# A change to a kernel

A Trainium2 kernel in Tile for eight cores. Each change is traced through the code before it is run; then its result is given, and at the end why.

## The inputs

From the reference program:

~~~python
kernel_name = 'mk_adaln_d1_jaxref_r8_e79170'
~~~

The reference program's inputs, by name, type and shape, before any split over the cores:

~~~text
L0_attn_x: bfloat16 [16, 256, 128]
L0_attn_h_filter: bfloat16 [4, 128]
L0_attn_g_filter: bfloat16 [4, 128]
L0_attn_h_synth: bfloat16 [4, 128]
L0_attn_g_synth: bfloat16 [4, 128]
L0_attn_norm_gamma: bfloat16 [128]
L0_attn_norm_beta: bfloat16 [128]
L0_ffn_ln1_w: bfloat16 [4, 128]
L0_ffn_ln2_w: bfloat16 [4, 128]
L0_ffn_wq: bfloat16 [4, 128, 1024]
L0_ffn_wk: bfloat16 [4, 128, 256]
L0_ffn_wv: bfloat16 [4, 128, 256]
L0_ffn_wo: bfloat16 [4, 1024, 128]
L0_ffn_wr: bfloat16 [4, 128, 8]
L0_ffn_wg: bfloat16 [4, 8, 128, 256]
L0_ffn_wu: bfloat16 [4, 8, 128, 256]
L0_ffn_wd: bfloat16 [4, 8, 256, 128]
L0_c: bfloat16 [16, 128]
L0_wmod: bfloat16 [128, 768]
~~~

## The kernel

This version passes the check below. Parts that the changes do not touch are left out, as marked.

~~~python
import heapq
import numpy as np
import concourse.bass as bass
import concourse.tile as tile
from concourse import mybir
DT = mybir.dt
F32, BF, F16 = DT.float32, DT.bfloat16, DT.float16
AF = mybir.ActivationFunctionType
OP = mybir.AluOpType
AX = mybir.AxisListType
PSUM = bass.MemoryType.PSUM
L, NB, S, C = 4, 2, 256, 128
# ... lines 13 to 15 left out
NPR, NQR, NP, NHD, NSG = 3, 3, 2, 4, 2
# ... lines 17 to 23 left out
        self.name, self.eng, self.dur, self.deps, self.fn = name, eng, dur, [d for d in deps if d is not None], fn
        self.take, self.give, self.table, self.bias = take, give, table, bias
        self.succ, self.end, self.start, self.ready, self.prio = [], None, None, 0.0, 0.0
class Plan:
# ... lines 28 to 30 left out
    def add(self, name, eng, dur, deps=(), fn=None, take=(), give=(), table=None, bias=0.0):
        t = Task(name, eng, dur, deps, fn, take, give, table, bias)
        t.idx = len(self.tasks)
        self.tasks.append(t)
        return t
    def run(self):
# ... lines 37 to 55 left out
        while left:
# ... lines 57 to 69 left out
            for e in sorted(engs):
# ... lines 71 to 104 left out
                for s in t.succ:
                    s.npred -= 1
                    lat = self.SLAT if s.eng == e else self.XLAT
                    s.ready = max(s.ready, t.end + lat)
                    if not s.npred:
                        pend[s.eng].append(s)
# ... lines 111 to 113 left out
def hi(ap_tile_slice):
    n = ap_tile_slice.shape[-1]
    return ap_tile_slice.bitcast(BF)[..., 1 : 2 * n : 2]
def kernel(tc, ins, outs):
    nc = tc.nc
    out = outs[0]
    V, A, G, T = nc.vector, nc.scalar, nc.gpsimd, nc.tensor
# ... lines 121 to 132 left out
    consts = np.concatenate([rope_np, onehot.reshape(128, 128), sel.reshape(128, 512)], 1).astype(np.float32)
    NCONST = consts.shape[1]
    cdram = nc.inline_tensor(consts, name="consts_tab")
    with (
        tc.tile_pool(name="const", bufs=1) as cp,
        tc.tile_pool(name="wts", bufs=1) as wp,
        tc.tile_pool(name="act", bufs=2) as ap_,
# ... lines 140 to 168 stand in the diff
        G.affine_select(out=blk_t[:], in_=blk_t[:], pattern=[[8, 16], [0, 8]], compare_op=OP.is_ge, fill=0.0, base=7, channel_multiplier=-1)
        blkm = blk_t[:].rearrange("p a b -> p (a b)")
        ct = cp.tile([128, NCONST], F32, name="ct")
        nc.sync.dma_start(out=ct[:], in_=cdram[:, :])
        rope3 = ct[:, 0:768].rearrange("p (h q) -> p h q", h=3)
        rope = [rope3[:, 1:3], rope3[:, 0:2]]
        oneh = ct[:, 768:896].rearrange("p (t c) -> p t c", t=4)
        selm = ct[:, 896:1408].rearrange("p (t c) -> p t c", t=4)
        onesb = cp.tile([128, 1], BF, name="onesb")
# ... lines 178 to 180 left out
        shift = cp.tile([128, 1], F32, name="shift")
        V.memset(shift[:], -SHIFT)
# ... lines 183 to 186 left out
        def load_weights(l):
            d = {}
            d["q"] = wp.tile([128, 1024], BF, name="wq", bufs=2)
            d["k"] = wp.tile([128, 256], BF, name="wk", bufs=2)
            d["v"] = wp.tile([128, 256], BF, name="wv", bufs=2)
            d["o"] = wp.tile([128, 4, 2, 128], BF, name="wo", bufs=2)
            d["rb"] = wp.tile([128, NE], BF, name="wrb", bufs=2)
            d["g"] = wp.tile([128, NE, 256], BF, name="wg", bufs=2)
            d["u"] = wp.tile([128, NE, 256], BF, name="wu", bufs=2)
            d["d"] = wp.tile([128, NE, 2, 128], BF, name="wd", bufs=2)
            qs = ins["L0_ffn_wq"][l].rearrange("p (j t two f) -> p t two j f", j=4, t=4, two=2, f=32)
            qd = d["q"][:].rearrange("p (t two j f) -> p t two j f", j=4, t=4, two=2, f=32)
            ks = ins["L0_ffn_wk"][l].rearrange("p (j two f) -> p two j f", j=4, two=2, f=32)
# ... lines 200 to 204 left out
            nc.sync.dma_start(out=d["v"][:], in_=ins["L0_ffn_wv"][l])
            wo_v = ins["L0_ffn_wo"][l].rearrange("(jj r t d) n -> r d t jj n", jj=2, r=2, t=4, d=64)
# ... lines 207 to 209 left out
            nc.sync.dma_start(out=d["rb"][:], in_=ins["L0_ffn_wr"][l])
            nc.sync.dma_start(out=d["g"][:], in_=ins["L0_ffn_wg"][l].rearrange("e h f -> h e f"))
            nc.sync.dma_start(out=d["u"][:], in_=ins["L0_ffn_wu"][l].rearrange("e h f -> h e f"))
            nc.sync.dma_start(out=d["d"][:], in_=ins["L0_ffn_wd"][l].rearrange("e (ff p) n -> p e ff n", p=128))
# ... lines 214 to 216 left out
        def pbank(shape, dt=F32, name="pp"):
            return ps.tile(shape, dt, name=name, tag="pp", bufs=2, offset=8192)
        ENG = mybir.EngineType
        X, Xin = [None, None], [None, None]
        def sub_hi(eng, dst, src):
            eng.tensor_tensor(dst, src, hi(src), OP.subtract)
# ... lines 223 to 236 stand in the diff
                n = len(tiles)
# ... lines 238 to 274 stand in the diff
            V.tensor_scalar(ca1[:], mod[:, 1:5:3, :], 1.0, None, OP.add)
            sa = mod[:, 0:4:3, :]
            def from_tok(p):
                return p[:, 0:S].rearrange("c (t p) -> c p t", t=2)
            def pairs(d):
                return d.rearrange("c (p t) -> c p t", t=2)
            V.tensor_scalar(pairs(h0[:, 0, 1 : S + 1]), from_tok(px[:, 0]), ca1[:, 0, 0:1], sa[:, 0, 0:1], OP.mult, OP.add)
            A.activation(pairs(h0[:, 1, 1 : S + 1]), from_tok(px[:, 1]), AF.Identity, scale=ca1[:, 0, 1:2], bias=sa[:, 0, 1:2])
            def tap(src, k, n):
                return src[:, :, k : k + n : 2][:, :, : n // 2]
            def analysis(src, n, filt, dst):
                V.tensor_scalar(dst, tap(src, 0, n), filt[:, 0:1], None, OP.mult)
# ... lines 287 to 297 stand in the diff
            gsg = cp.tile([128, 2, 2], F32, name="gsg")
            gab = cp.tile([128, 2, 2], F32, name="gab")
            mg = mod[:, 2:6:3, :]
            v6 = cp.tile([128, 3, 2], F32, name="v6")
# ... lines 302 to 308 stand in the diff
                V.tensor_scalar(gab[:], gab[:], 0.25, None, OP.max)
                V.scalar_tensor_tensor(gab[:], gsg[:], -1.0, gab[:], OP.add, OP.mult)
                G.tensor_scalar(v6[:, 0, :], gab[:, 0, :], gam, None, OP.mult)
                G.tensor_scalar(v6[:, 1, :], gab[:, 0, :], bet, None, OP.mult)
                G.tensor_copy(v6[:, 2, :], gab[:, 1, :])
                G.tensor_copy(v6h[:], v6[:].rearrange("p a b -> p (a b)"))
                G.tensor_tensor(v6l[:], v6[:].rearrange("p a b -> p (a b)"), v6h[:], OP.subtract)
            def rows_b():
                for k in range(3):
                    pr_ = pbank([128, 2, 128])
                    for b in range(NB):
                        for n, v_ in enumerate((v6h, v6l)):
                            T.matmul(pr_[:, b, :], lhsT=v_[:, 2 * k + b : 2 * k + b + 1].to_broadcast([128, 128]), rhs=idb[:], start=n == 0, stop=n == 1)
                    A.activation(rows[:, k], pr_[:], AF.Copy)
                for b in range(NB):
                    G.tensor_tensor(xg[:, b], xt[:, b], rows[:, 1, b : b + 1, :].to_broadcast([128, 2, 128]), OP.add)
            qn = cp.tile([128, NB, 64], F32, name="qn")
# ... lines 326 to 331 stand in the diff
            rows_a()
            V.scalar_tensor_tensor(qn[:], l2[:], 0.0, qn[:], OP.max, OP.add)
            ptq = scbank()
            T.transpose(ptq[:, 0, 0:128], l2[:].rearrange("p b n -> p (b n)"), idf)
# ... lines 336 to 352 stand in the diff
                bs = slice(64 * b, 64 * b + 64)
                T.matmul(pkv[:], lhsT=kvT[bs, 1, :], rhs=kvT[bs, 0, :], start=True, stop=True)
                V.tensor_tensor(kvm[:, b, 0, :], pkv[:], blkm, OP.mult)
            pnd = scbank()
# ... lines 357 to 369 stand in the diff
                        V.tensor_scalar(o_, a_, f_, None, OP.mult)
                    elif par not in seen and init != "acc":
                        V.scalar_tensor_tensor(o_, a_, f_, init[:, b, par : 2 * n : 2], OP.mult, OP.add)
                    else:
                        V.scalar_tensor_tensor(o_, a_, f_, o_, OP.mult, OP.add)
                    seen.add(par)
            both = slice(0, NB)
            low1v = low1[:, :, 1:129]
            den = cp.tile([128, 128], F32, name="den")
            synth(h2, 64, gs, 1, low1v, both, "zero")
            V.tensor_scalar(den[:], pnd[:, 0, 128:256], 1e-6, None, OP.add)
            V.reciprocal(den[:], den[:])
            V.tensor_tensor(low2[:, :, 1:65], pnd[:, 0, 0:128].rearrange("p (b n) -> p b n", b=NB), den[:].rearrange("p (b n) -> p b n", b=NB), OP.mult)
            synth(low2, 64, hs, 0, low1v, both, "acc")
            rows_b()
            x2 = cp.tile([128, NB, 2, 128], F32, name="x2")
            mvb, rsb = {}, {}
            pyt, pxx = [None] * 2, [None] * 2
            tt_ = [ap_.tile([128, 2, 128], F32, name=f"tn{b}", tag=f"rsum{b}", bufs=1) for b in range(NB)]
# ... lines 389 to 396 stand in the diff
                        T.transpose(self.src[:, t_, :], y[:, self.b, t_ : S : 2], idf)
                def stats(self, k):
                    self.mv = cp.tile([128, 2, 2], F32, name=f"mv{self.b}{k}")
                    self.rs = cp.tile([128, 2], F32, name=f"rs{self.b}{k}")
                    st = ap_.tile([128, 2, 6], F32, name="bst2")
                    for t_ in range(2):
                        V.bn_stats(st[:, t_, :], self.src[:, t_, :])
                    for t_ in range(2):
                        V.bn_aggr(self.mv[:, t_, :], st[:, t_, :])
                    V.tensor_scalar(self.rs[:], self.mv[:, :, 1], 1e-5, None, OP.add)
                def pw(self):
                    G.tensor_tensor(self.rs[:], self.rs[:], mhalf[:, 0:2], OP.pow)
                def scale(self):
                    for t_ in range(2):
                        V.tensor_scalar(tt_[self.b][:, t_, :], self.src[:, t_, :], self.mv[:, t_, 0:1], self.rs[:, t_ : t_ + 1], OP.subtract, OP.mult)
                def res(self):
                    b = self.b
                    V.tensor_tensor(x2[:, b], tt_[b][:], rows[:, 0, b : b + 1, :].to_broadcast([128, 2, 128]), OP.mult)
                    V.tensor_tensor(x2[:, b], x2[:, b], xg[:, b], OP.add)
                    self.src = x2[:, b]
                def xtr(self):
                    self.px = pbank([128, S])
                    for t_ in range(2):
                        T.transpose(self.px[:, t_ * 128 : t_ * 128 + 128], tt_[self.b][:, t_, :], idf)
                def xin(self):
                    b = self.b
                    X[b] = Xin[b] = cp.tile([128, S], F32, name=f"xin{b}")
# ... lines 424 to 430 stand in the diff
                    t = add("sc0", "V", 0.5, [t], self.scale, give=pp1)
                    t = add("res", "V", 0.75, [t], self.res)
                    t = add("st1", "V", 0.9, [t], lambda: self.stats(1))
                    t = add("pw1", "G", 0.6, [t], self.pw)
                    t = add("sc1", "V", 0.4, [t], self.scale)
                    t = add("xtr", "P", 0.45, [t], self.xtr, take=pp1)
                    return add("xin", "A", 0.45, [t], self.xin, give=pp1)
        class Norm:
            def __init__(self, l, b, kind, gain):
                self.key, self.gain = f"{kind}{b}", gain[:, l : l + 1]
            def tile(self, name, shape, dt=F32, bufs=1):
                return ap_.tile(shape, dt, name=f"{name}{self.key}", bufs=bufs)
            def sq(self):
                self.x = X[self.b]
                self.sq_ = self.tile("sq", [128, S])
                A.activation(self.sq_[:], self.x[:], AF.Square)
            def sql(self):
                self.sql_ = self.tile("sql", [128, S], BF)
                sub_hi(V, self.sql_[:], self.sq_[:])
            def pst(self):
                self.pst_ = pbank([128, 2])
                for i in range(2):
                    sl = slice(i * 128, (i + 1) * 128)
                    T.matmul(self.pst_[:, i : i + 1], lhsT=hi(self.sq_[:])[:, sl], rhs=onesb[:], start=True, stop=False)
                    T.matmul(self.pst_[:, i : i + 1], lhsT=self.sql_[:, sl], rhs=onesb[:], start=False, stop=True)
            def ms(self):
                self.ms_ = self.tile("ms", [128, 2])
                V.tensor_scalar(self.ms_[:], self.pst_[:], 1e-5, None, OP.add)
            def pw(self):
                G.tensor_tensor(self.ms_[:], self.ms_[:], mhalf[:, 0:2], OP.pow)
                self.rb_ = self.tile("rb", [128, 2], BF)
                self.rl_ = self.tile("rl", [128, 2], F16)
                G.tensor_copy(self.rb_[:], self.ms_[:])
                G.tensor_tensor(self.rl_[:], self.ms_[:], self.rb_[:], OP.subtract)
# ... lines 465 to 484 left out
        class Attn(Norm):
# ... lines 486 to 491 left out
            def proj(self, i):
                wsel = self.wk if i < 0 else self.wq[:, i]
                p = self.pq[i] = pbank([128, 2, S])
                for two in range(2):
                    T.matmul(p[:, two, :], lhsT=wsel[:, two, :], rhs=hi(self.h[:]), start=True, stop=False)
                    T.matmul(p[:, two, :], lhsT=wsel[:, two, :], rhs=self.hl[:], start=False, stop=True)
            def rope_mul(self, i):
                pr = self.pr[i] = ap_.tile([128, 2, 2, S], F32, name="pr", bufs=NPR)
                for a in range(2):
                    V.tensor_tensor(pr[:, a], self.pq[i][:], rope[a], OP.mult)
            def rope_add(self, i):
                pr = self.pr[i]
                r = ap_.tile([128, 2, S], F32, name=f"kr{self.b}" if i < 0 else f"qr{self.b}", bufs=1 if i < 0 else NQR)
                G.tensor_tensor(r[:], pr[:, :, 0, :], pr[:, :, 1, :], OP.add)
# ... lines 506 to 509 left out
            def v(self):
                self.pv = pbank([128, 2, 256])
                for kt in range(2):
                    sl = slice(kt * 128, (kt + 1) * 128)
                    T.matmul(self.pv[:, kt, :], lhsT=hi(self.h[:])[:, sl], rhs=self.w["v"][:], start=True, stop=False)
                    T.matmul(self.pv[:, kt, :], lhsT=self.hl[:, sl], rhs=self.w["v"][:], start=False, stop=True)
            def vcopy(self):
                self.vt = ap_.tile([128, 2, 4, 64], F32, name=f"vt{self.b}", bufs=1)
                A.activation(self.vt[:].rearrange("p k j d -> p k (j d)"), self.pv[:], AF.Copy)
            def row_max(self, t):
                qr, kr = self.qr[t], self.kr
                nm = ap_.tile([128, S], F32, name="nm", bufs=1)
                self.ones = ap_.tile([128, 128], F32, name="ones", bufs=1)
                V.memset(self.ones[:], 1.0)
                for qt in range(2):
                    n = 128 * (qt + 1)
                    sc = scbank()
                    for two in range(2):
                        for j in range(4):
                            js = slice(32 * j, 32 * j + 32)
                            T.matmul(
# ... lines 531 to 537 stand in the diff
                        compare_op=OP.is_ge, fill=-3e38, base=0, channel_multiplier=1,
                    )
                    mt = ap_.tile([128, 4, 32], F32, name="mt", bufs=1)
                    V.memset(mt[:], 0.0)
                    for j in range(4):
                        V.reduce_max(mt[:, j, 0:1], ms[:, j, 0 : qt + 1, :].rearrange("p c k -> p (c k)"), axis=AX.X)
                    pt = pbank([128, 128])
                    T.transpose(pt[:], mt[:].rearrange("p j k -> p (j k)"), idf)
                    V.tensor_scalar(nm[:, 128 * qt : n], pt[:], -1.0, None, OP.mult)
                return nm
            def s(self, t):
                qr, kr = self.qr[t], self.kr
                nm = self.row_max(t) if self.safe else None
                sc = self.sc[t] = scbank()
                for kt in range(2):
                    for two in range(2):
                        for j in range(4):
                            js = slice(32 * j, 32 * j + 32)
                            T.matmul(
                                sc[:, j, 256 * kt : 256 + 128 * kt],
                                lhsT=kr[js, two, 128 * kt : 128 * kt + 128],
                                rhs=qr[js, two, 128 * kt : S],
                                start=two == 0, stop=two == 1 and nm is None,
                            )
                    for j in range(4 if nm is not None else 0):
                        js = slice(32 * j, 32 * j + 32)
                        T.matmul(
                            sc[:, j, 256 * kt : 256 + 128 * kt], lhsT=self.ones[js, :], rhs=nm[js, 128 * kt : S],
# ... lines 566 to 579 stand in the diff
            def av(self, t):
                av = self.av_[t] = ps.tile([128, 2, S], F32, name="av", tag="av", offset=12288)
                for jj in range(2):
                    for kt in range(2):
                        for r in range(2):
                            T.matmul(
                                av[64 * r : 64 * r + 64, jj, 128 * kt : S],
                                lhsT=self.vt[:, kt, 2 * jj + r, :], rhs=self.prhs(t, 2 * jj + r, kt), start=kt == 0, stop=kt == 1,
                            )
            def avc(self, t):
                if t == 0:
                    self.ou = ap_.tile([128, 2, 4, S], F32, name=f"ou{self.b}", bufs=1)
                A.activation(self.ou[:, :, t, :], self.av_[t][:], AF.Copy)
# ... lines 593 to 605 stand in the diff
            def chk(self):
                k = 2 * (NB * self.l + self.b)
                junk = ap_.tile([128, S], BF, name="junk", bufs=1)
                V.tensor_scalar(junk[:], self.rsum[:], 1.0 / LIM, None, OP.is_gt, OP.add, accum_out=okc[:, k : k + 1])
                V.tensor_scalar(junk[:], self.rsum[:], LIM, None, OP.is_lt, OP.add, accum_out=okc[:, k + 1 : k + 2])
            def bc(self, tp):
                if tp == 0:
                    self.o = ap_.tile([128, 2, 4, S], F32, name="o", bufs=1)
                    self.ol = ap_.tile([128, 2, 4, S], F16, name="ol", bufs=1)
                    self.bcs = {}
                bcs = self.bcs[tp] = [pbank([128, 2, S]) for _ in range(2)]
                for t2 in range(2):
                    for jj in range(2):
                        js = slice(64 * jj, 64 * jj + 64)
                        T.matmul(bcs[jj][:, t2, :], lhsT=selm[js, 2 * tp + t2, :], rhs=self.rsum[js, :], start=True, stop=True)
            def om(self, tp, jj):
                ts_ = slice(2 * tp, 2 * tp + 2)
                V.tensor_tensor(self.o[:, jj, ts_, :], self.ou[:, jj, ts_, :], self.bcs[tp][jj][:], OP.mult)
            def olo(self, tp, jj):
                ts_ = slice(2 * tp, 2 * tp + 2)
                sub_hi(G if jj else V, self.ol[:, jj, ts_, :], self.o[:, jj, ts_, :])
            def wo(self):
                self.wop = pbank([128, S])
                n = 0
                for t in range(4):
                    for jj in range(2):
                        T.matmul(self.wop[:], lhsT=self.w["o"][:, t, jj, :], rhs=hi(self.o[:, jj, t, :]), start=n == 0, stop=False)
                        T.matmul(self.wop[:], lhsT=self.w["o"][:, t, jj, :], rhs=self.ol[:, jj, t, :], start=False, stop=n == 7)
                        n += 1
            def xo(self):
                X[self.b] = add_clip(self.x, self.wop[:], self.b)
            def plan(self, add, x):
                b = str(self.b)
                hl = self.plan_norm(add, x)
                def rope_t(i):
                    res = ("kr" if i < 0 else "qr") + b
                    q = add(f"q{i}", "P", 0.48, [hl], lambda: self.proj(i), take=[("pp", 1), ("pr", 1)])
                    pr = add(f"qp{i}", "V", 1.2, [q], lambda: self.rope_mul(i), give=[("pp", 1)], take=[(res, 1)])
                    return add(f"qa{i}", "G", 1.2, [pr], lambda: self.rope_add(i), give=[("pr", 1)])
                kr = rope_t(-1)
                v = add("v", "P", 0.48, [hl], self.v, take=[("pp", 1), ("vt" + b, 1)])
                vt = add("vc", "A", 0.5, [v], self.vcopy, give=[("pp", 1)])
# ... lines 648 to 660 stand in the diff
                    bc = add(f"bc{tp}", "P", 0.85, [rec] + avc, lambda tp=tp: self.bc(tp), take=[("pp", 2)] + ([("o", 1)] if tp == 0 else []))
                    for jj in (1, 0):
                        om = add(f"o{tp}{jj}", "V", 0.6, [bc], lambda tp=tp, jj=jj: self.om(tp, jj), give=[("pp", 1)])
                        lo.append(add(f"ol{tp}{jj}", "G" if jj else "V", 1.2 if jj else 0.6, [om], lambda tp=tp, jj=jj: self.olo(tp, jj)))
                wo = add("wo", "P", 1.9, lo, self.wo, take=[("pp", 1)], give=[("o", 1), ("ou" + b, 1)])
                xo = add("xo", "V", 0.65, [wo], self.xo, give=[("pp", 1)])
                add("chk", "V", 0.7, [rec], self.chk)
                return xo
        def add_clip(x, p, b):
            xn = ap_.tile([128, S], F32, name=f"x{b}", bufs=2)
# ... lines 671 to 673 left out
        class Moe(Norm):
# ... lines 675 to 679 left out
            def hlo(self):
                super().hlo()
                self.pieces = [hi(self.h[:]), self.hl[:]]
                if self.last:
                    hb = self.tile("hb", [128, S], BF)
                    V.tensor_copy(hb[:], self.h[:])
                    self.pieces = [hb[:]]
            def toks(self, tt):
                return slice(tt, S, 2) if self.last else slice(tt * 128, (tt + 1) * 128)
            def res_t(self):
                self.prt = pbank([128, 2, 128])
                for tt in range(2):
                    T.transpose(self.prt[:, tt, :], self.x[:, self.toks(tt)], idf)
# ... lines 693 to 743 left out
                    self.pyt = ps.tile([128, 2, 2, 128], F32, name="py", tag="av", offset=12288)
# ... lines 745 to 753 left out
            def acs(self, e):
                self.ys = ap_.tile([128, 2, 128], F32, name="ys", bufs=2)
                for tt in range(2):
                    A.activation(self.ys[:, tt, :], self.py[e][:, tt, :], AF.Copy, scale=self.comb[:, tt, e : e + 1])
                self.yse = getattr(self, "yse", {})
                self.yse[e] = self.ys
# ... lines 760 to 766 left out
            def ac(self, e):
                if e == 0:
                    self.acc = self.tile("acc", [128, 2, 128])
                acc, comb, py = self.acc, self.comb, self.py[e]
                for tt in range(2):
                    if e == 0 and not self.last:
                        V.tensor_scalar(acc[:, tt, :], py[:, tt, :], comb[:, tt, e : e + 1], None, OP.mult)
                    else:
                        prev = acc if e else self.xa
                        V.scalar_tensor_tensor(acc[:, tt, :], py[:, tt, :], comb[:, tt, e : e + 1], prev[:, tt, :], OP.mult, OP.add)
            def fin(self):
                self.pf = pbank([128, S])
                for tt in range(2):
                    T.transpose(self.pf[:, tt * 128 : tt * 128 + 128], self.acc[:, tt, :], idf)
            def xo(self):
                X[self.b] = add_clip(self.x, self.pf[:], self.b)
            def fin_last(self):
                b, acc = self.b, self.acc
                V.tensor_tensor(acc[:], acc[:], self.acc2[:], OP.add)
                V.tensor_scalar(acc[:], acc[:], 100.0, -100.0, OP.min, OP.max)
                V.tensor_tensor(acc[:], acc[:], rows[:, 2, b : b + 1, :].to_broadcast([128, 2, 128]), OP.mult)
                V.tensor_tensor(mine[:, b], acc[:], x2[:, b], OP.add)
            def plan(self, add, x):
                last = self.last
                hl = self.plan_norm(add, x)
                rt = add("rt", "P", 0.27, [hl], self.rt, take=[("pp", 1)])
                ta = add("ta", "V", 0.5, [rt], self.top2a, give=[("pp", 1)])
                th_ = add("th", "A", 0.1, [ta], self.top2t)
                tb = prev = add("tb", "V", 1.0, [th_], self.top2b)
                prev2 = None
                rc = None
                if last:
                    r_ = add("rst", "P", 0.25, [x], self.res_t, take=[("pp", 1)])
                    rc = add("rsc", "A", 0.26, [r_], self.res_c, give=[("pp", 1)])
                y = None
                for e in range(NE):
                    f_ = {n: (lambda f=getattr(self, n), e=e: f(e)) for n in ("gu", "sg", "hd", "hdl", "y", "ac")}
                    gu = add(f"gu{e}", "P", 0.5 if last else 1.0, [hl], f_["gu"], take=[("sc", 2), ("sg", 1)])
                    sg = add(f"sg{e}", "A", 0.48, [gu], f_["sg"], give=[("sc", 1)], take=[("hd", 1)], table="S")
                    hd = add(f"hd{e}", "V", 0.6, [sg], f_["hd"], give=[("sc", 1), ("sg", 1)])
# ... lines 807 to 813 stand in the diff
                if last:
                    return add("fin", "V", 1.3, [prev, prev2], self.fin_last)
                f = add("fin", "P", 0.22, [prev], self.fin, take=[("pp", 1)])
                return add("xo", "V", 0.65, [f], self.xo, give=[("pp", 1)])
        mine = cp.tile([128, NB, 2, 128], BF, name="mine")
        limits = dict(sc=4, pp=2, b6=1, b7=1, pr=NPR, hd=NHD, sg=NSG, o=1)
        for b in range(NB):
            limits.update({f"P{b}": NP, f"qr{b}": NQR, f"kr{b}": 1, f"vt{b}": 1, f"ou{b}": 1})
        pl = Plan(limits)
        for b in range(NB):
# ... lines 824 to 827 left out
            for n, st in enumerate(stages):
                def add(name, *a, **k):
                    return pl.add(f"{name}.{n}.{b}", *a, bias=LEAD[b][n], **k)
                x = st.plan(add, x)
        with tc.manual_schedule(engines={ENG.PE, ENG.Activation, ENG.DVE, ENG.Pool}):
            for t_ in pl.run():
                if t_.fn:
                    t_.fn()
# ... lines 836 to 838 left out
        po = pbank([1, 1])
        T.matmul(po[:], lhsT=okp[:], rhs=onesf[:], start=True, stop=True)
# ... lines 841 to 843 left out
        with tc.If(good < 128 * 2 * NB * L, preferred_fallthrough_block=False):
            X[:] = Xin
            for l in range(L):
                load_weights(l)
                for b in range(NB):
                    a = Attn(l, b, safe=True)
                    a.run_norm()
                    for i in range(-1, 4):
# ... lines 852 to 858 stand in the diff
                        for jj in range(2):
                            a.om(tp, jj); a.olo(tp, jj)
                    a.wo(); a.xo()
                for b in range(NB):
                    m = Moe(l, b)
                    m.run_norm(); m.rt(); m.top2a(); m.top2t(); m.top2b()
                    if m.last:
                        m.res_t(); m.res_c()
                    for e in range(NE):
# ... lines 868 to 871 left out
                        if m.last and e % 2:
                            m.acs(e); m.acg(e)
# ... lines 874 to 879 left out
        every = ap_.tile([128, NB, 8, 256], BF, name="every", tag="ou0", bufs=1)
# ... lines 881 to 886 left out
~~~

## The check

Each version is built for the chip and then run in the instruction-level simulator with its race detector on. The run must end, and the outputs must be finite and agree with the reference within bounds. A version can fail by a data race, a semaphore race, a deadlock, NaN or inf, wrong values, a read of memory that it has not written, or a refusal by the build. The simulator fills memory that was never written with NaN and refuses most reads of bytes that still belong to an earlier tile. Tile gives a tile its slot at its first write; tiles of one tag take their slots in the order in which the code first writes them, while other ready work may be reordered; a deadlock over slots is found when the kernel is built. The race detector takes semaphore waits and drains, with what follows from them, as order. Queue order serves between TensorE's matmuls and transposes, except in the row-tile case below; on another engine it does not order a compute instruction's write after an earlier compute instruction's read, whatever the distance. It also counts as data races, when nothing orders them, two engines on one PSUM bank and 32-partition quadrant, reads included; two matmuls from different row tiles of one tiling mode into one bank and quadrant; and two Pool instructions in which different Q7 cores both read or both write the same 16 partitions, the cores being counted from each operand's start partition. A wait on an engine's compute instruction covers its earlier compute instructions. Most reads of SBUF or PSUM bytes last written under another tensor's name are refused, padding included.

## Change 1, to the kernel above

~~~diff
--- before.py
+++ after.py
@@ -140,29 +140,32 @@
         tc.tile_pool(name="ps", bufs=1, space=PSUM) as ps,
     ):
         xt = cp.tile([128, NB, 2, 128], BF, name="xt")
-        for b in range(NB):
-            (nc.sync, nc.scalar)[b].dma_start(out=xt[:, b], in_=ins["L0_attn_x"][b].rearrange("(p t) c -> p t c", t=2))
+        va = cp.tile([2, 128], BF, name="va")
+        vb = cp.tile([8, 128], BF, name="vb")
+        vc = cp.tile([18, 128], BF, name="vc")
         wmod = cp.tile([128, 768], BF, name="wmod")
+        def rows_in(eng, dst, row, nm):
+            src = ins[nm]
+            n = src.shape[0] if len(src.shape) == 2 else 1
+            eng.dma_start(out=dst[row : row + n, :], in_=src[:, :] if len(src.shape) == 2 else src[:].unsqueeze(0))
+        rows_in(nc.sync, va, 0, "L0_c")
+        nc.sync.dma_start(out=xt[:], in_=ins["L0_attn_x"].rearrange("b (p t) c -> p b t c", t=2))
         nc.sync.dma_start(out=wmod[:], in_=ins["L0_wmod"][:, :])
+        rows_in(nc.sync, vb, 0, "L0_attn_h_filter")
+        rows_in(nc.sync, vb, 4, "L0_attn_g_filter")
+        warm = cp.tile([128, 1], F32, name="warm")
+        V.memset(warm[:], 0.0)
+        A.activation(warm[:], warm[:], AF.Exp)
         idf_t = cp.tile([128, 128], F32, name="idf")
         idf = idf_t[:]
         V.memset(idf, 1.0)
         G.affine_select(out=idf, in_=idf, pattern=[[-1, 128]], compare_op=OP.is_equal, fill=0.0, base=0, channel_multiplier=1)
         idb = cp.tile([128, 128], BF, name="idb")
         G.tensor_copy(idb[:], idf)
-        vecs = cp.tile([28, 128], BF, name="vecs")
-        row = 0
-        for i, (nm, n) in enumerate((
-            ("L0_c", 2), ("L0_attn_h_filter", 4), ("L0_attn_g_filter", 4), ("L0_attn_h_synth", 4),
-            ("L0_attn_g_synth", 4), ("L0_ffn_ln1_w", 4), ("L0_ffn_ln2_w", 4),
-            ("L0_attn_norm_gamma", 1), ("L0_attn_norm_beta", 1),
-        )):
-            src = ins[nm][:, :] if n > 1 else ins[nm][:].unsqueeze(0)
-            (nc.sync, nc.scalar, nc.sync, nc.scalar, nc.gpsimd)[i % 5].dma_start(out=vecs[row : row + n, :], in_=src)
-            row += n
-        warm = cp.tile([128, 1], F32, name="warm")
-        V.memset(warm[:], 0.0)
-        A.activation(warm[:], warm[:], AF.Exp)
+        for i, nm in enumerate(("L0_attn_h_synth", "L0_attn_g_synth", "L0_ffn_ln1_w", "L0_ffn_ln2_w")):
+            rows_in(nc.scalar, vc, 4 * i, nm)
+        for i, nm in enumerate(("L0_attn_norm_gamma", "L0_attn_norm_beta")):
+            rows_in(nc.scalar, vc, 16 + i, nm)
         blk_t = cp.tile([128, 16, 8], F32, name="blk")
         V.memset(blk_t[:], 1.0)
         G.affine_select(out=blk_t[:], in_=blk_t[:], pattern=[[-8, 16], [0, 8]], compare_op=OP.is_ge, fill=0.0, base=0, channel_multiplier=1)
@@ -223,14 +226,17 @@
         def scbank():
             return ps.tile([128, 4, 512], F32, name="sc", tag="sc", offset=0)
         with tc.manual_schedule(engines={ENG.PE, ENG.Activation, ENG.DVE, ENG.Pool}):
-            h0 = cp.tile([128, NB, S + 3], F32, name="h0")
-            l1 = cp.tile([128, NB, 128 + 3], F32, name="l1")
-            h1 = cp.tile([128, NB, 128 + 2], F32, name="h1")
-            h2 = cp.tile([128, NB, 64 + 2], F32, name="h2")
-            low2 = cp.tile([128, NB, 64 + 2], F32, name="low2")
-            low1 = cp.tile([128, NB, 128 + 2], F32, name="low1")
-            for t_ in (h0, l1, h1, h2, low2, low1):
-                V.memset(t_[:], 0.0)
+            pads = ap_.tile([128, 2048], F32, name="pads", tag="o", bufs=1)
+            used = [0]
+            def padded(n, right):
+                w = 1 + n + right
+                t_ = pads[:, used[0] : used[0] + NB * w].rearrange("p (b w) -> p b w", b=NB)
+                used[0] += NB * w
+                V.memset(t_[:, :, 0:1], 0.0)
+                V.memset(t_[:, :, n + 1 : w], 0.0)
+                return t_
+            h0, l1 = padded(S, 2), padded(128, 2)
+            h1, h2, low2, low1 = padded(128, 1), padded(64, 1), padded(64, 1), padded(128, 1)
             mv = cp.tile([128, 4, 2], F32, name="mv")
             rs = cp.tile([128, 4], F32, name="rs")
             def ln_stats(tiles, mv, rs):
@@ -238,37 +244,41 @@
                 st = ap_.tile([128, n, 6], F32, name=f"bst{n}")
                 for i, t_ in enumerate(tiles):
                     V.bn_stats(st[:, i, :], t_)
+                for i in range(n):
                     V.bn_aggr(mv[:, i, :], st[:, i, :])
                 V.tensor_scalar(rs, mv[:, :, 1], 1e-5, None, OP.add)
                 G.tensor_tensor(rs, rs, mhalf[:, 0:n], OP.pow)
             xts = [xt[:, i // 2, i % 2, :] for i in range(4)]
             ln_stats(xts, mv[:], rs[:])
-            pv = pbank([128, 28], BF)
-            T.transpose(pv[:], vecs[:], idb[:28, :28])
             vec = cp.tile([128, 28], F32, name="vec")
-            V.tensor_copy(vec[:], pv[:])
+            def columns(v_, n, at):
+                pv = pbank([128, n], BF)
+                T.transpose(pv[:], v_[:], idb[:n, :n])
+                V.tensor_copy(vec[:, at : at + n], pv[:])
             cT = vec[:, 0:2]
             hf, gf, hs, gs, ln1, ln2 = (vec[:, 2 + 4 * i : 6 + 4 * i] for i in range(6))
             gam, bet = vec[:, 26:27], vec[:, 27:28]
+            columns(va, 2, 0)
             th = cp.tile([128, 2], F32, name="th")
             A.activation(th[:], cT, AF.Tanh, scale=0.5)
             sc_ = cp.tile([128, 2], F32, name="sc2")
             V.scalar_tensor_tensor(sc_[:], th[:], 1.0, cT, OP.add, OP.mult)
             sclo = cp.tile([128, 2], F16, name="sclo")
             V.tensor_tensor(sclo[:], sc_[:], hi(sc_[:]), OP.subtract)
-            dgf = cp.tile([128, 4, 128], BF, name="dgf")
-            for k in range(4):
-                A.activation(dgf[:, k, :], idb[:], AF.Copy, scale=gf[:, k : k + 1])
-            xh = cp.tile([128, 4, 128], F32, name="xh")
+            pm = pbank([128, 6, 2])
+            for i in (0, 1, 2, 3, 4, 5):
+                T.matmul(pm[:, i, :], lhsT=wmod[:, i * 128 : (i + 1) * 128], rhs=hi(sc_[:]), start=True, stop=False)
+                T.matmul(pm[:, i, :], lhsT=wmod[:, i * 128 : (i + 1) * 128], rhs=sclo[:], start=False, stop=True)
+            xh = ap_.tile([128, 4, 128], F32, name="xh", tag="qr1", bufs=NQR)
             for i in range(4):
                 V.tensor_scalar(xh[:, i, :], xts[i], mv[:, i, 0:1], rs[:, i : i + 1], OP.subtract, OP.mult)
             px = scbank()
             for i in range(4):
                 T.transpose(px[:, i // 2, (i % 2) * 128 : (i % 2) * 128 + 128], xh[:, i, :], idf)
-            pm = pbank([128, 6, 2])
-            for i in (0, 1, 2, 3, 4, 5):
-                T.matmul(pm[:, i, :], lhsT=wmod[:, i * 128 : (i + 1) * 128], rhs=hi(sc_[:]), start=True, stop=False)
-                T.matmul(pm[:, i, :], lhsT=wmod[:, i * 128 : (i + 1) * 128], rhs=sclo[:], start=False, stop=True)
+            columns(vb, 8, 2)
+            dgf = cp.tile([128, 4, 128], BF, name="dgf")
+            for k in range(4):
+                A.activation(dgf[:, k, :], idb[:], AF.Copy, scale=gf[:, k : k + 1])
             mod = cp.tile([128, 6, 2], F32, name="mod")
             V.tensor_scalar(mod[:], pm[:], 0.5, None, OP.mult)
             ca1 = cp.tile([128, 2, 2], F32, name="ca1")
@@ -287,11 +297,12 @@
                 for k in range(1, 4):
                     V.scalar_tensor_tensor(dst, tap(src, k, n), filt[:, k : k + 1], dst, OP.mult, OP.add)
             analysis(h0, S, hf, l1[:, :, 1:129])
-            h0l = cp.tile([128, NB, S + 3], F16, name="h0l")
-            sub_hi(G, h0l[:], h0[:])
+            h0h = pads[:, 0 : NB * (S + 3)].bitcast(BF)[:, 1 : 2 * NB * (S + 3) : 2].rearrange("p (b w) -> p b w", b=NB)
+            h0l = ap_.tile([128, NB, S + 3], F16, name="h0l", tag="pr", bufs=NPR)
+            G.tensor_tensor(h0l[:], h0, h0h, OP.subtract)
             ph = pbank([128, NB, 128])
             for k in range(4):
-                for i, pc in enumerate((hi(h0[:]), h0l[:])):
+                for i, pc in enumerate((h0h, h0l[:])):
                     T.matmul(ph[:], lhsT=dgf[:, k, :], rhs=tap(pc, k, S), start=k == 0 and i == 0, stop=k == 3 and i == 1)
             l2 = cp.tile([128, NB, 64], F32, name="l2")
             analysis(l1, 128, hf, l2[:])
@@ -302,7 +313,7 @@
             v6h = cp.tile([128, 6], BF, name="v6h")
             v6l = cp.tile([128, 6], F16, name="v6l")
             rows = cp.tile([128, 3, 2, 128], F32, name="rows")
-            xg = cp.tile([128, NB, 2, 128], F32, name="xg")
+            xg = ap_.tile([128, NB, 2, 128], F32, name="xg", tag="vt1", bufs=1)
             def rows_a():
                 V.tensor_scalar(gsg[:], mg, 0.0, 2.0, OP.is_ge, OP.mult)
                 V.scalar_tensor_tensor(gab[:], mg, -1.0, mg, OP.mult, OP.max)
@@ -326,6 +337,7 @@
             V.tensor_scalar(qn[:], l2[:], 0.0, None, OP.min)
             A.activation(qn[:], qn[:], AF.Exp)
             A.activation(h1[:, :, 1:129], ph[:], AF.Copy)
+            columns(vc, 18, 10)
             fs = cp.tile([128, 2, 3], F32, name="fs")
             V.tensor_tensor(fs[:, 0, :], hs[:, 0:3], hs[:, 1:4], OP.add)
             V.tensor_tensor(fs[:, 1, :], gs[:, 0:3], gs[:, 1:4], OP.add)
@@ -336,17 +348,17 @@
             T.transpose(ptq[:, 1, 0:128], qn[:].rearrange("p b n -> p (b n)"), idf)
             kvT = cp.tile([128, 2, 128], F32, name="kvT")
             A.activation(kvT[:], ptq[:, 0:2, 0:128], AF.Copy)
-            y = cp.tile([128, NB, S], F32, name="y")
+            z = cp.tile([128, NB], F32, name="z")
+            V.reduce_sum(z[:], qn[:], axis=AX.X)
+            kvm = ap_.tile([128, NB, 2, 128], F32, name="kvm", tag="qr0", bufs=NQR)
+            for b in range(NB):
+                A.activation(kvm[:, b, 1, :], blkm, AF.Copy, scale=z[:, b : b + 1])
+            y = ap_.tile([128, NB, S], F32, name="y", tag="qr1", bufs=NQR)
             for par, k, f_ in ((0, 0, gs[:, 0:1]), (1, 1, fs[:, 1, 0:1]), (0, 1, fs[:, 1, 1:2]), (1, 2, fs[:, 1, 2:3]), (0, 2, gs[:, 3:4])):
                 tp_ = ap_.tile([128, NB, 128], F32, name="tp", tag="pr", bufs=NPR)
                 A.activation(tp_[:], h1[:, :, k : k + 128], AF.Copy, scale=f_)
                 first = (par == 0 and k == 0) or (par == 1 and k == 1)
                 G.tensor_tensor(y[:, :, par:S:2], (h0[:, :, 1 : S + 1] if first else y)[:, :, par:S:2], tp_[:], OP.add)
-            z = cp.tile([128, NB], F32, name="z")
-            V.reduce_sum(z[:], qn[:], axis=AX.X)
-            kvm = cp.tile([128, NB, 2, 128], F32, name="kvm")
-            for b in range(NB):
-                A.activation(kvm[:, b, 1, :], blkm, AF.Copy, scale=z[:, b : b + 1])
             analysis(l1, 128, gf, h2[:, :, 1:65])
             for b in range(NB):
                 pkv = pbank([128, 128])
@@ -357,13 +369,13 @@
             for i in (1, 0):
                 for b in range(NB):
                     T.matmul(pnd[:, 0, 128 * i + 64 * b : 128 * i + 64 * b + 64], lhsT=kvm[:, b, i, :], rhs=qn[:, b, :], start=True, stop=True)
-            def synth(src, n, ff, i, dst, b, init):
+            def synth(src, n, ff, i, dst, b, init, only=None):
                 ev, od = (dst[:, b, k : 2 * n : 2] for k in (0, 1))
                 taps = [(ev, 0, ff[:, 0:1]), (ev, 1, fs[:, i, 1:2]), (ev, 2, ff[:, 3:4]), (od, 1, fs[:, i, 0:1]), (od, 2, fs[:, i, 2:3])]
                 if init == "zero":
                     init = None
                 seen = set()
-                for o_, k, f_ in (taps[0], taps[3], taps[1], taps[4], taps[2]):
+                for o_, k, f_ in [(taps[0], taps[3], taps[1], taps[4], taps[2])[only]] if only is not None else (taps[0], taps[3], taps[1], taps[4], taps[2]):
                     a_ = src[:, b, k : k + n]
                     par = 0 if o_ is ev else 1
                     if par not in seen and init is None:
@@ -389,8 +401,8 @@
             class Pre:
                 def __init__(self, b):
                     self.b = b
-                def ysyn(self):
-                    synth(low1, 128, hs, 0, y, slice(self.b, self.b + 1), "acc")
+                def ysyn(self, n):
+                    synth(low1, 128, hs, 0, y, slice(self.b, self.b + 1), "acc", n)
                 def ytr(self):
                     self.src = pbank([128, 2, 128])
                     for t_ in range(2):
@@ -424,7 +436,9 @@
                     A.activation(pairs(X[b][:]), from_tok(self.px), AF.Identity, scale=ca1[:, 1, b : b + 1], bias=sa[:, 1, b : b + 1])
                 def plan(self, add, x):
                     pp1 = [("pp", 1)]
-                    t = add("ysyn", "V", 1.3, [x], self.ysyn)
+                    t = None
+                    for n in range(5):
+                        t = add(f"ysyn{n}", "V", 0.25, [t], lambda n=n: self.ysyn(n))
                     t = add("ytr", "P", 0.45, [t], self.ytr, take=pp1)
                     t = add("st0", "V", 0.9, [t], lambda: self.stats(0))
                     t = add("pw0", "G", 0.6, [t], self.pw)
@@ -531,7 +545,7 @@
                                 sc[:, j, 0:n], lhsT=qr[js, two, 128 * qt : n], rhs=kr[js, two, 0:n],
                                 start=two == 0, stop=two == 1,
                             )
-                    ms = ap_.tile([128, 4, 3, 128], F32, name=f"P{self.b}", bufs=NP)
+                    ms = ap_.tile([128, 4, 4, 128], F32, name=f"P{self.b}", bufs=NP)
                     V.tensor_copy(ms[:, :, 0 : qt + 1, :], sc[:, :, 0:n].rearrange("p j (c k) -> p j c k", k=128))
                     G.affine_select(
                         out=ms[:, :, qt, :], in_=ms[:, :, qt, :], pattern=[[0, 4], [-1, 128]],
@@ -566,14 +580,17 @@
                             start=False, stop=True,
                         )
             def ex(self, t):
-                P = self.P[t] = ap_.tile([128, 4, 3, 128], F32, name=f"P{self.b}", bufs=NP)
-                A.activation(P[:].rearrange("p j c q -> p j (c q)"), self.sc[t][:, :, 0:384], AF.Exp, scale=0.125, bias=0.0 if self.safe else shift[:])
+                P = self.P[t] = ap_.tile([128, 4, 4, 128], F32, name=f"P{self.b}", bufs=NP)
+                A.activation(P[:, :, 0:3, :].rearrange("p j c q -> p j (c q)"), self.sc[t][:, :, 0:384], AF.Exp, scale=0.125, bias=0.0 if self.safe else shift[:])
             def mk(self, t):
                 P = self.P[t]
                 G.affine_select(
                     out=P[:, :, 0:3:2, :], in_=P[:, :, 0:3:2, :], pattern=[[0, 4], [0, 2], [1, 128]],
                     compare_op=OP.is_ge, fill=0.0, base=0, channel_multiplier=-1,
                 )
+            def pa(self, t):
+                P = self.P[t]
+                G.tensor_tensor(P[:, :, 3, :], P[:, :, 1, :], P[:, :, 2, :], OP.add)
             def prhs(self, t, j, kt):
                 P = self.P[t]
                 return P[:, j, 0:2, :].rearrange("p c q -> p (c q)") if kt == 0 else P[:, j, 2, :]
@@ -593,13 +610,11 @@
             def sm(self, t):
                 if t == 0:
                     self.ssum = ps.tile([128, S], F32, name="ssum", tag="ss", offset=14336)
-                for kt in range(2):
-                    for j in range(4):
-                        T.matmul(
-                            self.ssum[32 * j : 32 * j + 32, 128 * kt : S],
-                            lhsT=oneh[:, t, :], rhs=self.prhs(t, j, kt), start=(t == 0 and kt == 0), stop=(t == 3 and kt == 1),
-                            skip_group_check=True,
-                        )
+                for j in range(4):
+                    T.matmul(
+                        self.ssum[32 * j : 32 * j + 32, :], lhsT=oneh[:, t, :], rhs=self.P[t][:, j, 0:4:3, :],
+                        start=t == 0, stop=t == 3, skip_group_check=True,
+                    )
             def rec(self):
                 self.rsum = ap_.tile([128, S], F32, name=f"rsum{self.b}", bufs=1)
                 V.reciprocal(self.rsum[:], self.ssum[:])
@@ -648,13 +663,14 @@
                 q = [rope_t(t) for t in range(4)]
                 sm, avc = None, []
                 for t in range(4):
-                    fs_ = {n: (lambda f=getattr(self, n), t=t: f(t)) for n in ("s", "ex", "mk", "av", "avc", "sm")}
+                    fs_ = {n: (lambda f=getattr(self, n), t=t: f(t)) for n in ("s", "ex", "mk", "pa", "av", "avc", "sm")}
                     s_ = add(f"s{t}", "P", 1.65, [kr, q[t]], fs_["s"], take=[("sc", 4), ("P" + b, 1)])
                     ex = add(f"ex{t}", "A", 1.3, [s_], fs_["ex"], give=[("sc", 4), ("qr" + b, 1)] + ([("kr" + b, 1)] if t == 3 else []), table="E")
                     mk = add(f"mk{t}", "G", 1.05, [ex], fs_["mk"])
                     av = add(f"av{t}", "P", 1.8, [mk, vt, sm], fs_["av"], take=[("b6", 1)] + ([("ou" + b, 1)] if t == 0 else []))
                     avc.append(add(f"avc{t}", "A", 0.48, [av], fs_["avc"], give=[("b6", 1)]))
-                    sm = add(f"sm{t}", "P", 0.85, [av], fs_["sm"], take=[("b7", 1)] if t == 0 else [], give=[("P" + b, 1)] + ([("vt" + b, 1)] if t == 3 else []))
+                    pa = add(f"pa{t}", "G", 1.2, [mk], fs_["pa"])
+                    sm = add(f"sm{t}", "P", 0.57, [av, pa], fs_["sm"], take=[("b7", 1)] if t == 0 else [], give=[("P" + b, 1)] + ([("vt" + b, 1)] if t == 3 else []))
                 rec = add("rec", "V", 1.65, [sm], self.rec, give=[("b7", 1)])
                 lo = []
                 for tp in range(2):
@@ -807,7 +823,7 @@
                     hdl = hd if last else add(f"hdl{e}", "G", 1.2, [hd], f_["hdl"])
                     y = add(f"y{e}", "P", 0.36 if last else 0.6, [hdl, y if e % 2 else None], f_["y"], take=[] if e % 2 else [("b6", 1)], give=[("hd", 1)])
                     if last and e % 2:
-                        t2 = add(f"acs{e}", "A", 0.45, [y, tb], lambda e=e: self.acs(e), give=[("b6", 1)])
+                        t2 = add(f"acs{e}", "A", 0.45, [y, tb, prev], lambda e=e: self.acs(e), give=[("b6", 1)])
                         prev2 = add(f"acg{e}", "G", 0.65 if e > 1 else 0.0, [t2, prev2], lambda e=e: self.acg(e))
                         continue
                     prev = add(f"ac{e}", "V", 0.52, [y, prev] + ([rc] if e == 0 else []), f_["ac"], give=[("b6", 1)] if e % 2 else [])
@@ -852,7 +868,7 @@
                         a.proj(i); a.rope_mul(i); a.rope_add(i)
                     a.v(); a.vcopy()
                     for t in range(4):
-                        a.s(t); a.ex(t); a.mk(t); a.av(t); a.avc(t); a.sm(t)
+                        a.s(t); a.ex(t); a.mk(t); a.pa(t); a.av(t); a.avc(t); a.sm(t)
                     a.rec()
                     for tp in range(2):
                         a.bc(tp)
~~~

### Trace

1. The hunks in order.
   - Inputs: one DMA for `xt`. `vecs` (28 rows) becomes `va` (2), `vb` (8) and `vc` (18). `warm` moves up.
   - Six padded tiles become views of `pads`, [128, 2048] F32, tag "o".
   - `bn_aggr` gets its own loop. `columns` does three transposes through "pp". `pm` moves up. `xh` goes to tag "qr1".
   - `h0h` is a bitcast view of `pads`. `h0l` goes to tag "pr" and `xg` to "vt1".
   - `columns(vc, 18, 10)` is placed before `fs`. `z` and `kvm` (tag "qr0") move up. `y` goes to "qr1".
   - `synth` gets `only`, and `ysyn` is split into five tasks.
   - `P` and `ms` widen to [128, 4, 4, 128]. `pa` is new, and `sm` does one matmul per j.
   - `acs` gains a dependency on `prev`. The fallback path calls `pa`.

2. Input rows. `vb` receives 4 rows at 0 and 4 at 4. `vc` receives rows 0, 4, 8, 12, then 16 and 17, which makes 18. The column map is c 0:2, hf 2:6, gf 6:10, hs 10:14, gs 14:18, ln1 18:22, ln2 22:26, gam 26, bet 27. `columns(va, 2, 0)`, `columns(vb, 8, 2)` and `columns(vc, 18, 10)` match that order. The transposes write BF from BF with even counts 2, 8 and 18 at the start of a bank. The Trainium skill's warning about odd counts in 2-byte PE transposes therefore does not bite.

3. Is any column of `vec` read before it is written? `cT` is read by the Tanh after `columns(va...)`. `gf` is read by `dgf` and `hf` by `analysis(h0...)`, both after `columns(vb...)`. `hs` and `gs` are first read in `fs`, directly after `columns(vc...)`. `gam` and `bet` are read in `rows_a`, whose call follows. All are closed in code order.

4. The "pp" slots in the prelude (2 buffers). `va` takes one, `pm` the other. `vb` reuses the first after V's copy of `va`. `ph` reuses `vb`'s slot after its copy, which stands before `ph` in the code. `vc` reuses `pm`'s slot after `V.tensor_scalar(mod[:], pm[:]...)`. On PE the order is `va`, `pm`, `px`, `vb`, `ph`, `vc`. The `vb` copy on V needs only PE work that needs `xh`, which is earlier on V. No cycle appears.

5. `pads` offsets. h0: w = 259, 518 elements, 0:518. l1: w = 131, 262, ending at 780. h1: w = 130, 260, ending at 1040. h2 and low2: 132 each, ending at 1304. low1: 260, ending at 1564. This fits 2048, and the "o" tile [128, 2, 4, 256] is also 2048 elements.

6. Whole-tile memsets are gone; is an interior element unwritten? `padded` zeroes column 0 and columns n+1 to w−1.
   - h0: 1:257 written per b by V and A through `pairs`, all 256. Columns 257 and 258 are memset.
   - l1 1:129, h2 1:65: by `analysis`. h1 1:129: by A from `ph`. low2 1:65: by V.
   - low1 1:129: by `synth(... "zero")`, whose first two taps, even then odd, take the `init is None` path and overwrite.
   - The largest tap is k = 3 on h0, 3:259:2, inside 259.
   The tail 1564:2048 is never read.

7. `h0h`: 518 F32 elements bitcast to 1036 BF, `1:1036:2`, gives 518 upper halves, rearranged to [2, 259]. That matches `h0` and `h0l`. All 518 source elements are written by step 6.

8. Slot sharing in "pr" (3 buffers). `h0l` takes one and the first two `tp` the others. The third `tp` needs `h0l` released, that is, the `ph` matmuls done. A has already copied `h1` from `ph` before any `tp`, so the wait is satisfied by earlier work. Size 1036 bytes fits the larger `pr` slot.

9. "qr0", "qr1", "vt1": `kvm`, `xh`, `y` and `xg` are 512 F32 elements, equal to `qr` [2, 256] and `vt` [2, 4, 64]. `kvm` is last read by `pnd`'s matmuls and `xh` by `px`'s transposes, both before the plan runs. `y` and `xg` live into both Pre chains.

10. Can an Attn write of "qr1", "vt1" or "o" stand ahead of the last Pre read on which it must wait? Batch 1's own Pre chain precedes its Attn. The other batch matters: `ytr` and `res` of batch 0 against the third `qr1` and the `vc` of batch 1. `pads` matters too: `ysyn` of both batches must precede the first `om` on V. The ysyn chain starts with `t = None`, so all are ready at time zero, about 2.5 us of V work in total. The first `om` waits for Norm, projections, four `s`/`ex`/`mk`/`sm` rounds and `rec`, above 10 us of listed durations. A bad order would need a very uneven `LEAD`, a line left out; nothing printed shows one.

11. Does splitting `ysyn` change values? `only` picks one of the same five taps in the same order. With `init == "acc"` and `seen` empty, the first branch fails (`init is None` is false), the second fails, and the else branch accumulates. Tasks are chained, so each batch gets all five taps.

12. `P` contents. c = 0 is kt 0, q 0:128. c = 1 is kt 0, q 128:256. c = 2 is kt 1, q 128:256. `ex` writes 0:3, `mk` masks 0 and 2, and `pa` writes 3 = 1 + 2 after `mk`. `P[t][:, j, 0:4:3, :]` picks c = 0 and 3, 256 columns, which are the key sums for q 0:128 and q 128:256. The one-hot sum over partitions is linear, so the result equals the old two matmuls. `sm` depends on `pa`, and only `sm` gives "P" back. The fallback calls `a.pa(t)` before `a.sm(t)`.

13. Is the new `sm` operand legal? `pa` on Pool has SBUF operands only. The moving operand is [128, 2, 128] in a step of 384 elements, in F32 as before, and N = 256 is below 512. The output is [32, 256] while the operand is 3-D with the same count. Whether the builder compares shapes or only counts is not shown; the hardware patterns allow it. A residual risk of refusal stays.

14. Accumulation in `ssum`: `start=t == 0` per j clears and writes quadrant j over all 256 columns; t = 1 to 3 add to it. Each j has its own quadrant, and the row span is the full 128 partitions, so there are no different row tiles.

15. `ms`: it writes and reads only 0:qt+1, so the wider fourth part is not read. `acs` depending on `prev`, the `ac` of the even expert, adds an order and no cycle: that `ac` depends only on its own `y`, on earlier `ac` and on `rc`.

16. Space: `P` grows by 2 KiB in 4 slots, 8192 bytes. Freed are 6256 (padded tiles), 2048 each for `xh`, `xg`, `y` and `kvm`, and 1036 for `h0l`, about 15 KiB. The row tiles and padding cost under 1 KiB. The total falls.

17. Weighing. No fault was followed to a failure. The riskiest new access is the `sm` read of `P[..., 3, :]`; `add(f"sm{t}", ..., [av, pa], ...)` closes it. The shape check of step 13 and the unseen schedule of step 10 remain as small doubts. The forecast is that the version passes.

Verdict before the run: it passes the check (chance of passing: 80 in 100).

### Result

The version passed the check.

## Why change 1 passed

A near version deadlocked:

~~~text
concourse.bass_interp.DeadlockException: Deadlock detected!
Tile py_4383 (needed by I-4384, InstMatmult from kernel.py::768) is waiting for a slot of tag 'av' of pool 'ps' (bufs=1); all of that tag's slots are held by py_4342.
If the tiles on a line above must be live at the same time, raise bufs= for their tag or give some of them another tag.
If tiles on the same bytes must be live at the same time, give one of them other bytes, for example with offset= or a larger ring window.
Core 0, ins I-4385, InstMatmult from kernel.py::768 deadlocked waiting for instruction I-4384, InstMatmult from kernel.py::768 to start in instruction I-4385
[cut]
~~~

From that version to this one:

~~~diff
--- before.py
+++ after.py
@@ -824,5 +824,5 @@
                     y = add(f"y{e}", "P", 0.36 if last else 0.6, [hdl, y if e % 2 else None], f_["y"], take=[] if e % 2 else [("b6", 1)], give=[("hd", 1)])
                     if last and e % 2:
-                        t2 = add(f"acs{e}", "A", 0.45, [y, tb], lambda e=e: self.acs(e), give=[("b6", 1)])
+                        t2 = add(f"acs{e}", "A", 0.45, [y, tb, prev], lambda e=e: self.acs(e), give=[("b6", 1)])
                         prev2 = add(f"acg{e}", "G", 0.65 if e > 1 else 0.0, [t2, prev2], lambda e=e: self.acg(e))
                         continue
~~~

The near version broke at the PSUM tile `py` (tag "av", one slot), shared by two experts. In the last Moe, `ac` on V reads the even expert's half and `acs` on A the odd one's. Plan counts the slot as `b6`: even `y` takes it, and `acs` gives it back.

In this version `acs` depends on `[y, tb, prev]`, and at odd e `prev` is the even expert's `ac`. `b6` therefore returns only after both readers are planned, so the next `y` is written after both.

The near version had `[y, tb]`. There `acs` could return `b6` before the even `ac` was placed, so the next pair's `y` could be written first. The message fits that state: `py_4383`, needed by a matmul, waits for a slot of 'av' that `py_4342` holds. It does not name the missing reader; likely it is an even `ac` queued on V behind work that needs PE.

The rule, from code and message: return a token only after the last reader of its slot. The kernel before the change also has `[y, tb]` and passes. Nothing printed there forces the order, so likely its schedule placed `ac` early enough; `run` is partly left out.

The trace in hindsight. The trace reached the outcome without the main reason. Step 15 is where the deciding line came up; it asked only whether the new edge makes a cycle and missed that it holds back `b6`. Step 17 ranked the `sm` read first instead.

Step 15 is false in "depends only on its own `y`, on earlier `ac` and on `rc`": for e = 0, `prev` is `tb`. Step 10 is false in "so all are ready at time zero": each later `ysyn` waits for the one before it, so one per batch has no predecessor.

Step 10 also leaned on unprinted `LEAD`, and step 13 left the builder's shape check open; the pass settles both for this build and simulator run, not for a chip.

To carry over. When a planned kernel gives back a one-slot PSUM token in one reader's task, check that this task depends on every other reader of the tile, above all when the readers sit on different engines.
